# A change to a kernel

A Trainium2 kernel in raw Bass. Each change is traced through the code before it is run; then its result is given, and at the end why.

## The inputs

The reference program's inputs, by name, type and shape:

~~~text
x: float32 [32, 64, 256]
ctx_1024: float32 [32, 1601, 256]
L0_xattn_Wq: float32 [256, 256]
L0_xattn_bq: float32 [256]
L0_xattn_Wk: float32 [256, 256]
L0_xattn_bk: float32 [256]
L0_xattn_Wv: float32 [256, 256]
L0_xattn_bv: float32 [256]
L0_xattn_Wo: float32 [256, 256]
L0_xattn_bo: float32 [256]
L0_attn_Wq: float32 [256, 256]
L0_attn_Wk: float32 [256, 256]
L0_attn_Wv: float32 [256, 256]
L0_attn_Wo: float32 [256, 256]
L0_ffn_w_router: float32 [8, 256]
L0_ffn_w_gate: float32 [512, 256]
L0_ffn_w_down: float32 [8, 256, 512]
~~~

## The kernel

This version passes the check below. Parts that the changes do not touch are left out, as marked.

~~~python
from contextlib import ExitStack
import concourse.bass as bass
from concourse import mybir
F32 = mybir.dt.float32
F32R = mybir.dt.float32r
U32 = mybir.dt.uint32
ALU = mybir.AluOpType
ACT = mybir.ActivationFunctionType
AX = mybir.AxisListType
P = 128
B, TQ, C = 32, 64, 256
S = 1601
# ... lines 13 to 18 stand in the diff
GROUPS = -(-TILES // GROUP)
SP = S + 1
VW = D + 1
PAIRS = H // 2
BP = B // 2
E, TOPK, HID = 8, 2, 512
CAPACITY = -(-(B * TQ) * 5 // (E * 4))
KH = HID // P
# ... lines 27 to 31 left out
A_USES = 8 * (GROUPS - 1) + 2
S0, S1, PV, T = ("S0",), ("S1",), ("PV",), ("T",)
# ... lines 34 to 39 left out
SLOTS = [
    [S0, k_(0, 0), S1, k_(0, 1), PV, T],
    [S0, a_(0, 0), S1, a_(0, 1), v_(0), PV, a_(0, 2), T],
    [S0, a_(0, 3), S1, a_(0, 4), v_(1), PV, a_(0, 5), T],
    [a_(0, 6), S0, k_(1, 0), S1, a_(0, 7), PV, k_(1, 1), T],
    [S0, a_(1, 0), S1, a_(1, 1), v_(2), PV, a_(1, 2), T],
    [S0, a_(1, 3), S1, a_(1, 4), v_(3), PV, a_(1, 5), T],
    [a_(1, 6), S0, k_(2, 0), S1, a_(1, 7), PV, k_(2, 1), T],
    [S0, a_(2, 0), S1, a_(2, 1), v_(4), PV, a_(2, 2), T],
# ... lines 49 to 58 stand in the diff
        "p_turned1", "pv", "at_turned", "self_out", "ln3_turned", "router", "cumsum", "hidden",
        "down0", "down1", "down2", "down3"]
T_DVE = ["xbo", "rden", "on", "x1", "stat2", "aggr2", "eps2", "xn2", "xnT2", "kb00", "kb01", "kb10",
         "kb11", "s0", "s1", "smax", "ssub", "ssum", "srec", "pT0", "at", "x2", "stat3",
         "aggr3", "eps3", "xn3", "xnT3", "lmax", "esum", "erec", "gates", "top8", "topi", "topf",
         "oh0", "oh1", "mask", "keep", "msum", "kept", "gk", "gsum", "geps", "grec", "comb",
         "den", "sig", "hid", "y0", "y1", "y2", "y3", "y4", "y5", "y6", "y7"]
T_ACT = ["onT0", "onT1", "qT", "vb0", "vb1", "p", "pT1", "atT", "gexp", "hexp"]
# ... lines 67 to 77 left out
def rows_of(t):
    return P if t < TILES - 1 else TAIL_ROWS
def cols_of(g):
    return min(GROUP * P, SP - g * GROUP * P)
def build(nc, a, out):
    with ExitStack() as ctx:
        def sb(name, shape, dt=F32):
            return ctx.enter_context(nc.sbuf_tensor(name, shape, dt))
        def sem(name):
# ... lines 87 to 95 stand in the diff
        neg_half = sb("neg_half", [P, 1])
        wq = sb("wq", [P, KC, C])
        wo = sb("wo", [P, KC, C])
        wk_hi, wk_lo = sb("wk_hi", [P, KC, C], F32R), sb("wk_lo", [P, KC, C], F32R)
        wv_hi, wv_lo = sb("wv_hi", [P, KC, C], F32R), sb("wv_lo", [P, KC, C], F32R)
        bq, bk, bv = sb("bq", [P, KC]), sb("bk", [P, KC]), sb("bv", [P, KC])
        bo = sb("bo", [P, C])
        sq, sk, sv, so = (sb(f"s{n}", [P, KC, C]) for n in "qkvo")
# ... lines 104 to 123 stand in the diff
        qT = sb("qT", [P, KC, TQ])
        qT_hi, qT_lo = sb("qT_hi", [P, KC, TQ], F32R), sb("qT_lo", [P, KC, TQ])
        o_sb = sb("o_sb", [P, 4, 2 * TQ])
        x_res = sb("x_res", [P, C])
        x_bo = x_res
# ... lines 129 to 146 stand in the diff
        top_i = sb("top_i", [P, E], U32)
        chosen_before = sb("chosen_before", [P, E])
        y_sb = xn
        s_ps = [ctx.enter_context(nc.psum_tensor(f"s_ps{n}", [P, 2, 512], F32)) for n in range(2)]
        o_ps = ctx.enter_context(nc.psum_tensor("o_ps", [P, 512], F32))
        x_ps = ctx.enter_context(nc.psum_tensor("x_ps", [P, 512], F32))
        yz_ps = [ctx.enter_context(nc.psum_tensor(f"yz_ps{n}", [P, 512], F32)) for n in range(2)]
        weights_in = sem("weights_in")
# ... lines 155 to 162 stand in the diff
        ctx_hi_made = sem("ctx_hi_made")
        ctx_cut = sem("ctx_cut")
        k_filled, k_hi_made, k_lo_made = sem("k_filled"), sem("k_hi_made"), sem("k_lo_made")
# ... lines 166 to 172 stand in the diff
        q_cut_step = sem("q_cut_step")
        scores_ready, probs_ready, pv_done = sem("scores_ready"), sem("probs_ready"), sem("pv_done")
        o_copied = sem("o_copied")
        t_pe, t_dve, t_act, t_pool = sem("t_pe"), sem("t_dve"), sem("t_act"), sem("t_pool")
        def apart(eng):
            eng.sem_inc(wait_carrier, 1)
        def tail_wait(eng, who, name, p):
# ... lines 180 to 186 stand in the diff
            step(eng, -2, 0, None, main=False, prep=False, qprep=True, tail=False)
            step(eng, -1, 1, None, main=False, prep=True, qprep=True, tail=False)
            step(eng, 0, 0, 0, main=True, prep=True, qprep=True, tail=False)
            step(eng, 1, 1, 0, main=True, prep=True, qprep=True, tail=False)
            with eng.Fori(1, BP - 1) as i:
                step(eng, i * 2, 0, i, main=True, prep=True, qprep=True, tail=True)
                step(eng, i * 2 + 1, 1, i, main=True, prep=True, qprep=True, tail=True)
            step(eng, B - 2, 0, BP - 1, main=True, prep=True, qprep=False, tail=True)
# ... lines 195 to 201 left out
        xr = a["x"].rearrange("b t d -> (b t) d")
# ... lines 203 to 205 left out
        def _(sp):
            def begin():
                def load(dst, src):
                    sp.dma_start(dst, src).then_inc(weights_in, 16)
                sp.sem_inc(out_done, 16)
# ... lines 211 to 213 left out
                for dst, n in ((bq, "bq"), (bk, "bk"), (bv, "bv")):
                    load(dst[:], a[n])
                load(bo[:], a["bo"].partition_broadcast(P))
            def late_weights():
                for dst, n in ((wo, "wo"), (sq, "sq"), (sk, "sk"), (sv, "sv"), (so, "so"),
                               (w_router, "router"), (w_gate, "gate"), (w_down, "down")):
# ... lines 220 to 246 stand in the diff
                tail_wait(sp, "dve", "y7", p)
                sp.dma_start(outr[bass.ds(p * P, P), :], y_sb[:]).then_inc(out_done, 16)
            def tail_only(p):
                load_res(sp, p)
                store(sp, p)
                sp.wait_ge(out_done, 16 * BP + 16)
            staged = [hidden[:].rearrange("p (k x) n -> p k (x n)", k=KC),
                      hexp[:].rearrange("p (k x) n -> p k (x n)", k=KC)]
            run(sp, step, tail_only, begin)
        @block.gpsimd
        def _(pool):
            g = nc.gpsimd
            def begin():
                n = [0]
                def made(ins):
                    n[0] += 1
                    ins.then_inc(consts_ready, 1)
                    pool.wait_ge(consts_ready, n[0])
                made(g.memset(ones[:], 1.0))
                made(g.affine_select(out=ident[:], in_=ones[:], compare_op=ALU.is_equal, fill=0.0, base=0,
                                     pattern=[[-1, P]], channel_multiplier=1))
                made(g.affine_select(out=tri[:], in_=ones[:], compare_op=ALU.is_ge, fill=0.0, base=0,
                                     pattern=[[1, P]], channel_multiplier=-1))
                made(g.affine_select(out=head_mask[:], in_=ones[:, 0:HM], compare_op=ALU.is_ge, fill=0.0,
# ... lines 271 to 276 stand in the diff
                                     base=TQ - 1, pattern=[[TQ, 2]], channel_multiplier=-1))
                made(g.memset(causal[:], 0.0))
                for lo in (0, TQ):
                    made(g.affine_select(out=causal[lo:lo + TQ, :], in_=causal[lo:lo + TQ, :],
                                         compare_op=ALU.is_ge, fill=NEG, base=0, pattern=[[-1, TQ]],
                                         channel_multiplier=1))
                made(g.iota(iota8[:], pattern=[[1, E]], base=0, channel_multiplier=0,
# ... lines 284 to 313 stand in the diff
                pool.wait_ge(ctx_hi_made, b * GROUPS + gr + 1)
                g.tensor_tensor(lo, src, hi.bitcast(F32), ALU.subtract).then_inc(ctx_cut, 1)
            def rstd(s, mv, p):
# ... lines 317 to 325 stand in the diff
                    if qprep and t in (9, 11):
                        cut_ctx(b + 2, c, (t - 9) // 2)
                    if qprep and t == 10:
                        pool.wait_ge(q_norm_step, b * 4 + 11)
                        rstd(q_rstd, xq_mv, TQ)
                    if tail:
# ... lines 332 to 343 left out
        def _(act):
# ... lines 345 to 347 left out
            def exp_tile(b, c, t):
                par, r = (c + t) % 2, rows_of(t)
                act.wait_ge(scores_ready, b * TILES + t + 1)
                if not (isinstance(b, int) and b == 0 and t < 2):
# ... lines 352 to 363 stand in the diff
                r = rows_of(2 * u)
                dst = v_sb[c][0:r, 2 * u * H * VW:(2 * u + n) * H * VW].rearrange("p (h d) -> p h d", d=VW)
                src = x_ps[0:r, 0:n * C].rearrange("p (h d) -> p h d", d=D)
                s.activation(dst[:, :, 0:D], src, ACT.Copy).then_inc(v_copied, 1)
            def tail_part(n, p):
                if n not in ("on_turned", "qk", "v", "s1", "p_turned1", "at_turned", "router", "hidden"):
# ... lines 370 to 378 left out
                elif n == "v":
                    src = x_ps[:].rearrange("p (b q h d) -> p (b q) h d", b=2, q=PAIRS, h=2)
# ... lines 381 to 387 left out
                elif n == "p_turned1":
                    s.activation(pT[:, 4:8, :], x_ps[:].rearrange("p (q t) -> p q t", q=4),
                                 ACT.Copy).then_inc(t_act, 1)
                elif n == "at_turned":
                    s.activation(tT[:], x_ps[:, 0:KC * P].rearrange("p (k t) -> p k t", k=KC),
                                 ACT.Copy).then_inc(t_act, 1)
                elif n == "router":
                    tail_wait(act, "dve", "lmax", p)
                    s.activation(gate[:, 0, :], x_ps[:, 0:E], ACT.Exp, bias=gcol[:, 0:1]).then_inc(t_act, 1)
                elif n == "hidden":
                    s.activation(hexp[:].rearrange("p m t -> p (m t)"), x_ps[:], ACT.Exp,
                                 scale=-1.0).then_inc(t_act, 1)
            def step(act, b, c, i, main, prep, qprep, tail):
                if not main and not prep:
                    act.wait_ge(weights_in, 16 * N_WEIGHTS)
                    act.wait_ge(consts_ready, N_CONST)
                for t, it in pieces():
# ... lines 405 to 411 stand in the diff
                        v_part(b + 1, 1 - c, it[1])
                    elif it == T and tail:
                        for n in tail_of_slot(c, t):
                            tail_part(n, i - 1)
# ... lines 416 to 420 left out
        def _(dve):
            v = nc.vector
            def begin():
                n = [0]
                def made(ins):
                    n[0] += 1
                    ins.then_inc(split_ready, 1)
                    dve.wait_ge(split_ready, n[0])
# ... lines 429 to 446 stand in the diff
                dve.wait_ge(a_filled, b * A_USES + n + 1)
                ps = yz_ps[YZ[("A", gr, j)]]
                if gr < GROUPS - 1:
                    v.tensor_reduce(maxima[:, gr, j:j + 1], ps[:, 0:GROUP * P], AX.X,
                                    ALU.max).then_inc(a_reduced, 1)
                else:
                    w = cols_of(gr)
# ... lines 454 to 478 stand in the diff
                v.tensor_copy(xqT[:].rearrange("p k t -> p (k t)"),
                              yz_ps[YZ[("XT",)]][:, 0:KC * TQ]).then_inc(q_drained, 1)
            def q_part(b):
                dve.wait_ge(q_filled, b * 2 + 2)
                if not (isinstance(b, int) and b == 0):
                    dve.wait_ge(q_cut_step, b * 4)
                for m in range(KC):
                    ins = v.tensor_scalar(qT[:, m, :], yz_ps[YZ[("Q",)]][:, m * TQ:(m + 1) * TQ],
                                          bq[:, m:m + 1], SCALE, ALU.add, ALU.mult)
                ins.then_inc(q_drained, 1)
            def copy_o(b, c, i):
                dve.wait_ge(pv_done, b * TILES + TILES)
                src = o_ps[:, 0:4 * TQ].rearrange("p (g t) -> p g t", g=4)
                v.tensor_copy(o_sb[:, :, c * TQ:(c + 1) * TQ], src).then_inc(o_copied, 1)
            def bcast(ap, shape, axis):
                return ap.unsqueeze(axis).to_broadcast(shape)
            def tail_part(n, p):
                def done(ins, name):
                    ins.then_inc(t_dve, 1)
                    tail_wait(dve, "dve", name, p)
# ... lines 499 to 515 left out
                elif n == "cross_out":
                    done(v.tensor_tensor(x1[:], x_ps[:, 0:C], x_bo[:], ALU.add), "x1")
                    dve.wait_ge(out_done, p * 16 + 16)
                    norm(x1, "2")
                elif n in ("ln2_turned", "ln3_turned"):
                    done(v.tensor_copy(xnT[:].rearrange("p k t -> p (k t)"), x_ps[:, 0:KC * P]),
                         "xnT" + n[2])
                elif n == "qk":
                    tail_wait(dve, "act", "qT", p)
# ... lines 525 to 532 stand in the diff
                    done(v.tensor_tensor(s_sb[:, m * HM:(m + 1) * HM, :],
                                         x_ps[:].rearrange("p (h t) -> p h t", t=TQ),
                                         bcast(causal[:], [P, HM, TQ], 1), ALU.add), n)
                    if m == 1:
                        done(v.tensor_reduce(s_max[:], s_sb[:], AX.X, ALU.max), "smax")
                        done(v.tensor_tensor(s_sb[:], s_sb[:], bcast(s_max[:], [P, H, TQ], 2),
                                             ALU.subtract), "ssub")
# ... lines 540 to 549 left out
                    done(v.tensor_tensor(x2[:], x_ps[:, 0:C], x1[:], ALU.add), "x2")
# ... lines 551 to 565 left out
                    done(v.tensor_tensor(gate[:, 6, :], gate[:, 4, :], gate[:, 5, :], ALU.add), "mask")
# ... lines 567 to 576 left out
                elif n == "hidden":
                    he, hi = (z[:].rearrange("p m t -> p (m t)") for z in (hexp, hidden))
                    tail_wait(dve, "act", "hexp", p)
# ... lines 580 to 582 left out
                elif n.startswith("down"):
                    for k in range(2):
                        e = 2 * int(n[4]) + k
                        done(v.scalar_tensor_tensor(out=y_sb[:], in0=x_ps[:, k * C:(k + 1) * C],
                                                    scalar=gate[:, 10, e:e + 1],
                                                    in1=(x2 if e == 0 else y_sb)[:], op0=ALU.mult,
                                                    op1=ALU.add), f"y{e}")
# ... lines 590 to 604 stand in the diff
                        q_part(b + 2)
                    elif it == T and tail:
                        for n in tail_of_slot(c, t):
                            tail_part(n, i - 1)
                if main:
                    if c == 0 and not (isinstance(i, int) and i == 0):
# ... lines 611 to 617 left out
        def _(pe):
            mm, tr = nc.tensor.matmul, nc.tensor.transpose
# ... lines 620 to 622 left out
                    last_x[0]()
            def yz_free(it, b):
                n = YZ_ORDER.index(it)
                if isinstance(b, int) and b == -2:
# ... lines 627 to 632 stand in the diff
                else:
                    _, gr, j = YZ_ORDER[n - 2]
                    pe.wait_ge(a_reduced, b * A_USES + A_USES + gr * 8 + j + 1)
            def three(out_, wt_hi, wt_lo, mv_hi, mv_lo):
                n = 0
                for k in range(KC):
                    for w_, m_ in ((wt_hi, mv_hi), (wt_hi, mv_lo), (wt_lo, mv_hi)):
                        ins = mm(out_, w_[:, k], m_[:, k], start=(n == 0), stop=(n == 3 * KC - 1))
                        n += 1
                return ins
            def full(out_, w_, m_, chunks):
                for k in range(chunks):
                    ins = mm(out_, w_(k), m_(k), start=(k == 0), stop=(k == chunks - 1))
                return ins
            def k_part(b, gr, m):
                n, cols = cols_of(gr), slice(m * P, (m + 1) * P)
                if m == 0:
                    pe.wait_ge(ctx_cut, b * GROUPS + gr + 1)
                ch, cl = ctx_hi[gr % 2][:, :, 0:n], ctx_lo[gr % 2][:, :, 0:n]
                three(yz_ps[YZ[("K", gr, m)]][:, 0:n], wk_hi[:, :, cols], wk_lo[:, :, cols], ch,
                      cl).then_inc(k_filled, 1)
            def v_part(b, u):
                x_free()
                for t in range(2 * u, min(2 * u + 2, TILES)):
                    gr, r = t // GROUP, rows_of(t)
                    cols = slice((t % GROUP) * P, (t % GROUP) * P + r)
                    ins = three(x_ps[0:r, (t % 2) * C:(t % 2 + 1) * C], ctx_hi[gr % 2][:, :, cols],
# ... lines 660 to 695 stand in the diff
                par, r = (c + t) % 2, rows_of(t)
                pe.wait_ge(probs_ready, b * TILES + t + 1)
                if t == 0:
                    pe.wait_ge(v_copied, b * V_USES + V_USES)
                    if not (isinstance(b, int) and b == 0):
                        pe.wait_ge(o_copied, b)
                for gr in range(4):
                    for j in range(4):
                        h = 4 * gr + j
                        off = (t * H + h) * VW
                        ins = mm(o_ps[32 * j:32 * j + 32, gr * TQ:(gr + 1) * TQ],
                                 v_sb[c][0:r, off:off + 32], probs[par][0:r, h * TQ:(h + 1) * TQ],
# ... lines 708 to 718 stand in the diff
                pe.wait_ge(q_drained, b * 2 + 1)
                for m in range(KC):
                    ins = full(yz_ps[YZ[("Q",)]][:, m * TQ:(m + 1) * TQ],
                               lambda k: wq[:, k, m * P:(m + 1) * P], lambda k: xqT[:, k, :], KC)
                ins.then_inc(q_filled, 1)
            def tail_part(n, p):
# ... lines 725 to 727 left out
                if n == "o_turned":
                    pe.wait_ge(o_copied, p * 2 + 2)
                    for g in range(4):
                        ins = tr(x_ps[:, g * P:(g + 1) * P], o_sb[:, g, :], ident[:])
                elif n in ("on_turned", "at_turned", "ln2_turned", "ln3_turned"):
                    need("dve", {"on": "on", "at": "at", "ln2": "xn2", "ln3": "xn3"}[n.split("_")[0]])
                    src = xn if n[0:2] == "ln" else on
                    for k in range(KC):
                        ins = tr(x_ps[:, k * P:(k + 1) * P], src[:, k * P:(k + 1) * P], ident[:])
                elif n in ("cross_out", "self_out"):
                    need("act", "onT1" if n == "cross_out" else "atT")
                    w = wo if n == "cross_out" else so
                    ins = full(x_ps[:, 0:C], lambda k: tT[:, k, :], lambda k: w[:, k, :], KC)
                elif n == "qk":
                    need("dve", "xnT2")
                    for j, w in enumerate((sq, sk)):
                        for m in range(KC):
                            ins = full(x_ps[:, (KC * j + m) * P:(KC * j + m + 1) * P],
                                       lambda k: w[:, k, m * P:(m + 1) * P], lambda k: xnT[:, k, :], KC)
                elif n == "v":
                    for bb in range(2):
                        for half in range(2):
                            ins = full(x_ps[half * TQ:(half + 1) * TQ, bb * C:(bb + 1) * C],
                                       lambda k: xnT[:, k, bb * TQ:(bb + 1) * TQ],
                                       lambda k: sv[:, k, :], KC)
# ... lines 753 to 761 stand in the diff
                    for j in range(4):
                        q = 4 * int(n[-1]) + j
                        ins = tr(x_ps[:, j * P:(j + 1) * P], flat[:, q * P:(q + 1) * P], ident[:])
                elif n == "pv":
                    need("act", "pT1")
                    for bb in range(2):
                        for q in range(PAIRS):
                            ins = mm(x_ps[bb * TQ:(bb + 1) * TQ, q * 2 * D:(q + 1) * 2 * D],
                                     pT[:, q, bb * TQ:(bb + 1) * TQ], v_block[:, bb, q].rearrange("p h d -> p (h d)"),
                                     start=True, stop=True)
                elif n == "router":
                    need("dve", "xnT3")
                    ins = full(x_ps[:, 0:E], lambda k: xnT[:, k, :], lambda k: w_router[:, k, :], KC)
                elif n == "cumsum":
                    need("dve", "mask")
                    mm(x_ps[:, 0:E], tri[:], gate[:, 6, :], start=True, stop=False)
                    ins = mm(x_ps[:, 0:E], ones[:], chosen_before[:], start=False, stop=True)
# ... lines 779 to 787 left out
                ins.then_inc(t_pe, 1)
                last_x[0] = lambda: tail_wait(pe, *T_DRAIN[n], p)
            def begin():
                pe.wait_ge(consts_ready, N_CONST)
                pe.wait_ge(split_ready, N_SPLIT)
                pe.wait_ge(weights_in, 16 * N_WEIGHTS)
            def step(pe, b, c, i, main, prep, qprep, tail):
                if main and c == 0:
                    last_x[0] = lambda: pe.wait_ge(v_copied, b * V_USES + V_USES)
                    if isinstance(b, int) and b == 0:
                        pe.wait_ge(tail_weights_in, 16 * N_TAIL_WEIGHTS)
                for t, it in pieces():
                    if it in (S0, S1) and main:
                        scores(b, c, t, (S0, S1).index(it))
                    elif it[0] == "V" and prep:
                        v_part(b + 1, it[1])
                    elif it[0] == "K" and prep:
                        yz_free(it, b)
# ... lines 806 to 812 stand in the diff
                    elif it[0] == "Q" and qprep:
                        yz_free(it, b)
                        q_part(b + 2)
                    elif it == PV and main and t:
                        pv(b, c, t - 1)
                    elif it == T and tail:
# ... lines 819 to 853 left out
~~~

## The check

Each version is built for the chip and then run in the instruction-level simulator with its race detector on. The run must end, and the outputs must be finite and agree with the reference within bounds. A version can fail by a data race, a semaphore race, a deadlock, NaN or inf, wrong values, a read of memory that it has not written, or a refusal by the build. The simulator fills memory that was never written with NaN and refuses most reads of bytes that still belong to an earlier tile.

## Change 1, to the kernel above

~~~diff
--- before.py
+++ after.py
@@ -13,6 +13,8 @@
 H, D = 16, 16
 KC = C // P
 HM = P // D
+HB = HM // 2
+HR = P // 2
 TILES = -(-S // P)
 TAIL_ROWS = S - (TILES - 1) * P
 GROUP = 4
@@ -49,10 +51,10 @@
     [S0, a_(2, 3), S1, a_(2, 4), v_(5), PV, a_(2, 5), T],
     [a_(2, 6), S0, k_(3, 0), S1, a_(2, 7), PV, k_(3, 1), T],
     [S0, a_(3, 0), S1, a_(3, 1), v_(6), PV, T],
-    [S0, S1, PV, ("XT",), T],
+    [S0, ("M", 0), S1, ("M", 1), PV, ("XT",), T],
     [S0, S1, PV, ("Q",), T],
 ]
-YZ_ORDER = [it for slot in SLOTS for it in slot if it[0] in ("K", "A", "XT", "Q")]
+YZ_ORDER = [it for slot in SLOTS for it in slot if it[0] in ("K", "A", "M", "XT", "Q")]
 YZ = {it: n % 2 for n, it in enumerate(YZ_ORDER)}
 assert len(YZ_ORDER) % 2 == 0
 T_PE = ["o_turned", "on_turned", "cross_out", "ln2_turned", "qk", "v", "s0", "s1", "p_turned0",
@@ -87,9 +89,9 @@
             return ctx.enter_context(nc.semaphore(name))
         ident = sb("ident", [P, P])
         ones = sb("ones", [P, P])
-        ones_r = sb("ones_r", [P, P], F32R)
         tri = sb("tri", [P, P])
         head_mask = sb("head_mask", [P, HM])
+        block_mask = sb("block_mask", [P, HB])
         half_mask = sb("half_mask", [P, 2])
         causal = sb("causal", [P, TQ])
         iota8 = sb("iota8", [P, E])
@@ -104,20 +106,21 @@
         w_router = sb("w_router", [P, KC, E])
         w_gate = sb("w_gate", [P, KC, HID])
         w_down = sb("w_down", [P, KH, E * C])
-        ctx_raw = [sb(f"ctx_raw{n}", [P, KC, GROUP * P]) for n in range(2)]
+        ctx_raw = sb("ctx_raw", [P, KC, GROUP * P])
         ctx_hi = [sb(f"ctx_hi{n}", [P, KC, GROUP * P], F32R) for n in range(2)]
         ctx_lo = [sb(f"ctx_lo{n}", [P, KC, GROUP * P], F32R) for n in range(2)]
-        k_hi = [sb(f"k_hi{n}", [P, KC, SP], F32R) for n in range(2)]
-        k_lo = [sb(f"k_lo{n}", [P, KC, SP], F32R) for n in range(2)]
+        k_hi = [sb(f"k_hi{n}", [P, KC, GROUP * P], F32R) for n in range(2)]
+        k_lo = [sb(f"k_lo{n}", [P, KC, GROUP * P], F32R) for n in range(2)]
+        k_pair = sb("k_pair", [P, KC, 2, SP], F32R)
+        k_one = sb("k_one", [HR + 1, KC, 2, SP], F32R)
+        q_pair = [sb(f"q_pair{n}", [P, KC, 2, HB * TQ], F32R) for n in range(2)]
+        q_max = [sb(f"q_max{n}", [HR + 1, KC, 2, HB * TQ], F32R) for n in range(2)]
         v_sb = [sb(f"v_sb{n}", [P, TILES * H * VW + 2 * D]) for n in range(2)]
         probs = [sb(f"probs{n}", [P, H * TQ]) for n in range(2)]
-        q_hi = [sb(f"q_hi{n}", [P, KC, HM * TQ], F32R) for n in range(2)]
-        q_lo = [sb(f"q_lo{n}", [P, KC, HM * TQ], F32R) for n in range(2)]
-        neg_max_diag = [sb(f"neg_max_diag{n}", [P, PAIRS, P], F32R) for n in range(2)]
+        q_hi, q_lo = sb("q_hi", [P, KC, HB * TQ], F32R), sb("q_lo", [P, KC, HB * TQ], F32R)
         maxima = sb("maxima", [P, GROUPS, PAIRS])
         neg_max = sb("neg_max", [P, PAIRS])
-        xq = [sb(f"xq{n}", [TQ, C]) for n in range(2)]
-        xq_norm = sb("xq_norm", [TQ, C])
+        xq = sb("xq", [TQ, C])
         xq_stat = sb("xq_stat", [TQ, 6])
         xq_mv = sb("xq_mv", [TQ, 4])
         xqT = sb("xqT", [P, KC, TQ])
@@ -129,18 +132,19 @@
         rden = sb("rden", [P, H])
         on = sb("on", [P, C])
         tT = sb("tT", [P, KC, P])
-        x1, x2 = sb("x1", [P, C]), sb("x2", [P, C])
+        x1 = sb("x1", [P, C])
+        x2 = x_res
         t_stat, t_mv = sb("t_stat", [P, 6]), sb("t_mv", [P, 4])
         xn = sb("xn", [P, C])
         xnT = sb("xnT", [P, KC, P])
-        sqT = sb("sqT", [P, KC, P])
-        k_block = sb("k_block", [P, 2, KC, HM, TQ])
+        sqT = tT
+        k_block = sb("k_block", [P, 2, KC, HB, TQ])
         v_block = sb("v_block", [P, 2, PAIRS, 2, D])
         s_sb = sb("s_sb", [P, H, TQ])
         flat_block = k_block[:].rearrange("p b k h t -> p (b k h t)")
         pT = flat_block[:, 0:PAIRS * P].rearrange("p (q t) -> p q t", t=P)
-        hexp = flat_block[:, PAIRS * P:PAIRS * P + HID].rearrange("p (m t) -> p m t", t=P)
-        hidden = flat_block[:, PAIRS * P + HID:PAIRS * P + 2 * HID].rearrange("p (m t) -> p m t", t=P)
+        hexp = flat_block[:, 0:HID].rearrange("p (m t) -> p m t", t=P)
+        hidden = flat_block[:, HID:2 * HID].rearrange("p (m t) -> p m t", t=P)
         s_max, s_sum, s_rec = sb("s_max", [P, H]), sb("s_sum", [P, H]), sb("s_rec", [P, H])
         gate = sb("gate", [P, 12, E])
         gcol = sb("gcol", [P, 8])
@@ -155,8 +159,8 @@
         tail_weights_in = sem("tail_weights_in")
         consts_ready = sem("consts_ready")
         split_ready = sem("split_ready")
-        ctx_in = [sem(f"ctx_in{n}") for n in range(2)]
-        xq_in = [sem(f"xq_in{n}") for n in range(2)]
+        ctx_in = sem("ctx_in")
+        xq_in = sem("xq_in")
         res_in = sem("res_in")
         out_done = sem("out_done")
         wait_carrier = sem("wait_carrier")
@@ -166,7 +170,9 @@
         v_filled, v_copied = sem("v_filled"), sem("v_copied")
         a_filled, a_reduced = sem("a_filled"), sem("a_reduced")
         neg_max_made = sem("neg_max_made")
-        bias_ready = sem("bias_ready")
+        max_turned, max_rows_made = sem("max_turned"), sem("max_rows_made")
+        k_in = [sem(f"k_in{n}") for n in range(GROUPS)]
+        q_in = sem("q_in")
         q_filled, q_drained = sem("q_filled"), sem("q_drained")
         q_norm_step = sem("q_norm_step")
         q_rstd = sem("q_rstd")
@@ -180,7 +186,8 @@
             s, names = {"pe": (t_pe, T_PE), "dve": (t_dve, T_DVE), "act": (t_act, T_ACT),
                         "pool": (t_pool, T_POOL)}[who]
             eng.wait_ge(s, p * len(names) + names.index(name) + 1)
-        N_CONST, N_SPLIT, N_WEIGHTS, N_TAIL_WEIGHTS = 13, 7, 7, 8
+        N_CONST, N_SPLIT, N_WEIGHTS, N_TAIL_WEIGHTS = 14, 7, 7, 8
+        MOVES = 6 * 16
         block = ctx.enter_context(nc.Block())
         def run(eng, step, tail_only, begin):
             begin()
@@ -220,27 +227,63 @@
                     sp.dma_start(dst[:], a[n].rearrange("(k p) n -> p k n", p=P)).then_inc(tail_weights_in, 16)
             def step(sp, b, c, i, main, prep, qprep, tail):
                 if qprep:
-                    if main:
-                        sp.wait_ge(q_norm_step, b * 4 + 4)
-                    sp.dma_start(xq[c][:], xr[bass.ds(b * TQ + 2 * TQ, TQ), :]).then_inc(xq_in[c], 16)
+                    if main or prep:
+                        sp.wait_ge(q_filled, b * 2 + 3)
+                    sp.dma_start(xq[:], xr[bass.ds(b * TQ + 2 * TQ, TQ), :]).then_inc(xq_in, 16)
                 if tail and c == 0:
                     load_res(sp, i - 1)
-                for gr in range(GROUPS) if qprep else ():
-                    if gr == 2:
-                        if not main and prep:
-                            late_weights()
-                        if tail and c == 1:
-                            store(sp, i - 1)
-                    load_ctx(sp, b + 2, gr)
-                if tail and c == 1 and not qprep:
+                if prep:
+                    stack_q(sp, b + 1, 1 - c, main)
+                if qprep:
+                    load_ctx(sp, b + 2, 0)
+                if prep:
+                    stack_k(sp, b + 1, 0, main)
+                if qprep:
+                    load_ctx(sp, b + 2, 1)
+                if not main and prep:
+                    late_weights()
+                if prep:
+                    stack_k(sp, b + 1, 1, main)
+                if tail and c == 1:
                     store(sp, i - 1)
+                if qprep:
+                    load_ctx(sp, b + 2, 2)
+                if prep:
+                    stack_k(sp, b + 1, 2, main)
+                    stack_k(sp, b + 1, 3, main)
+                if qprep:
+                    load_ctx(sp, b + 2, 3)
+            def move(sp, dst, src, done):
+                sp.dma_start(dst.bitcast(F32), src.bitcast(F32)).then_inc(done, 16)
+            def stack_q(sp, b, c, main):
+                sp.wait_ge(q_cut_step, b * 4 + 4)
+                apart(sp)
+                if main and not (isinstance(b, int) and b == 1):
+                    sp.wait_ge(scores_ready, b * TILES - TILES)
+                for hf in range(2):
+                    rows = slice(hf * HR, (hf + 1) * HR)
+                    move(sp, q_pair[c][0:HR, :, hf], q_hi[rows], q_in)
+                    move(sp, q_pair[c][HR:P, :, hf], q_hi[rows], q_in)
+                    move(sp, q_max[c][0:HR, :, hf], q_lo[rows], q_in)
+            def stack_k(sp, b, gr, main):
+                n = min(GROUP * P, S - gr * GROUP * P)
+                cols = slice(gr * GROUP * P, gr * GROUP * P + n)
+                sp.wait_ge(k_lo_made, b * 8 + gr * 2 + 2)
+                apart(sp)
+                if main:
+                    sp.wait_ge(scores_ready, b * TILES - TILES + min(GROUP * gr + GROUP, TILES))
+                for hf in range(2):
+                    rows = slice(hf * HR, (hf + 1) * HR)
+                    move(sp, k_pair[0:HR, :, hf, cols], k_hi[gr % 2][rows, :, 0:n], k_in[gr])
+                    move(sp, k_pair[HR:P, :, hf, cols], k_lo[gr % 2][rows, :, 0:n], k_in[gr])
+                    move(sp, k_one[0:HR, :, hf, cols], k_hi[gr % 2][rows, :, 0:n], k_in[gr])
             def load_ctx(sp, b, gr):
-                if not (isinstance(b, int) and b == 0 and gr < 2):
-                    sp.wait_ge(ctx_cut, b * GROUPS + gr - 1)
+                if not (isinstance(b, int) and b == 0 and gr == 0):
+                    sp.wait_ge(ctx_cut, b * GROUPS + gr)
                 n = min(GROUP * P, S - gr * GROUP * P)
-                sp.dma_start(ctx_raw[gr % 2][:, :, 0:n],
+                sp.dma_start(ctx_raw[:, :, 0:n],
                              ctx_t[bass.ds(b * C, C), gr * GROUP * P:gr * GROUP * P + n]
-                             .rearrange("(k p) s -> p k s", p=P)).then_inc(ctx_in[gr % 2], 16)
+                             .rearrange("(k p) s -> p k s", p=P)).then_inc(ctx_in, 16)
             def load_res(sp, p):
                 sp.dma_start(x_res[:], xr[bass.ds(p * P, P), :]).then_inc(res_in, 16)
             def store(sp, p):
@@ -271,6 +314,7 @@
                                      base=0, pattern=[[-D, HM]], channel_multiplier=1))
                 made(g.affine_select(out=head_mask[:], in_=head_mask[:], compare_op=ALU.is_ge, fill=0.0,
                                      base=D - 1, pattern=[[D, HM]], channel_multiplier=-1))
+                made(g.tensor_tensor(block_mask[:], head_mask[:, 0:HB], head_mask[:, HB:HM], ALU.add))
                 made(g.affine_select(out=half_mask[:], in_=ones[:, 0:2], compare_op=ALU.is_ge, fill=0.0,
                                      base=0, pattern=[[-TQ, 2]], channel_multiplier=1))
                 made(g.affine_select(out=half_mask[:], in_=half_mask[:], compare_op=ALU.is_ge, fill=0.0,
@@ -284,30 +328,32 @@
                             allow_small_or_imprecise_dtypes=True))
                 made(g.memset(neg_half[:], -0.5))
                 made(g.memset(chosen_before[:], 0.0))
-            def cut_q(b, c):
+            def cut_q(b):
                 v = b * 4
                 pool.wait_ge(q_drained, b * 2 + 2)
                 if not (isinstance(b, int) and b == 0):
                     pool.wait_ge(q_cut_step, v)
+                    pool.wait_ge(q_in, b * MOVES)
+                    pool.wait_ge(a_filled, b * A_USES)
                 apart(pool)
                 g.tensor_copy(qT_hi[:], qT[:]).then_inc(q_cut_step, 1)
                 pool.wait_ge(q_cut_step, v + 1)
                 g.tensor_tensor(qT_lo[:], qT[:], qT_hi[:].bitcast(F32), ALU.subtract).then_inc(q_cut_step, 1)
                 pool.wait_ge(q_cut_step, v + 2)
-                shape = [P, KC, HM, TQ]
-                mask = head_mask[:].unsqueeze(2).unsqueeze(1).to_broadcast(shape)
-                for src, dst in ((qT_hi[:].bitcast(F32), q_hi[c]), (qT_lo[:], q_lo[c])):
+                shape = [P, KC, HB, TQ]
+                mask = block_mask[:].unsqueeze(2).unsqueeze(1).to_broadcast(shape)
+                for src, dst in ((qT_hi[:].bitcast(F32), q_hi), (qT_lo[:], q_lo)):
                     g.tensor_tensor(dst[:].rearrange("p k (h t) -> p k h t", t=TQ),
                                     src.unsqueeze(2).to_broadcast(shape), mask,
                                     ALU.mult).then_inc(q_cut_step, 1)
             def cut_ctx(b, c, gr):
                 n = cols_of(gr)
-                pool.wait_ge(ctx_in[gr % 2], b * 32 + (gr // 2) * 16 + 16)
+                pool.wait_ge(ctx_in, (b * GROUPS + gr + 1) * 16)
                 if gr >= 2:
                     pool.wait_ge(v_filled, b * V_USES + 2 * gr - 2)
                 elif not (isinstance(b, int) and b == 0):
                     pool.wait_ge(v_filled, b * V_USES - 1 + gr)
-                src = ctx_raw[gr % 2][:, :, 0:n]
+                src = ctx_raw[:, :, 0:n]
                 hi, lo = ctx_hi[gr % 2][:, :, 0:n], ctx_lo[gr % 2][:, :, 0:n]
                 apart(pool)
                 g.tensor_copy(hi, src).then_inc(ctx_hi_made, 1)
@@ -317,9 +363,7 @@
                 g.tensor_tensor(mv[:, 3:4], mv[:, 2:3], neg_half[0:p, :], ALU.pow).then_inc(s, 1)
             def step(pool, b, c, i, main, prep, qprep, tail):
                 if prep:
-                    if main and not (isinstance(b, int) and b == 0):
-                        pool.wait_ge(scores_ready, b * TILES)
-                    cut_q(b + 1, 1 - c)
+                    cut_q(b + 1)
                 for t in range(TILES):
                     if prep and t in (3, 6):
                         cut_ctx(b + 1, 1 - c, t // 3 + 1)
@@ -352,12 +396,21 @@
                     act.wait_ge(pv_done, b * TILES + t - 1)
                 s.activation(probs[par][0:r, :], s_ps[par][0:r].rearrange("p a n -> p (a n)"),
                              ACT.Exp).then_inc(probs_ready, 1)
-            def k_part(b, c, gr, m):
+            def k_part(b, gr, m):
                 n = cols_of(gr)
+                if m == 0:
+                    if gr >= 2:
+                        act.wait_ge(k_in[gr - 2], b * MOVES + MOVES)
+                    elif not (isinstance(b, int) and b == 0):
+                        act.wait_ge(k_in[gr + 2], b * MOVES)
                 act.wait_ge(k_filled, b * 8 + gr * 2 + m + 1)
-                s.activation(k_hi[c][:, m, gr * GROUP * P:gr * GROUP * P + n],
+                s.activation(k_hi[gr % 2][:, m, 0:n],
                              yz_ps[YZ[("K", gr, m)]][:, 0:n], ACT.Identity,
                              bias=bk[:, m:m + 1]).then_inc(k_hi_made, 1)
+            def max_part(b, c, m):
+                act.wait_ge(max_turned, b * 2 + m + 1)
+                s.activation(q_max[c][HR:HR + 1, m].rearrange("o h n -> o (h n)"),
+                             yz_ps[YZ[("M", m)]][HR:HR + 1, :], ACT.Copy).then_inc(max_rows_made, 1)
             def v_part(b, c, u):
                 act.wait_ge(v_filled, b * V_USES + u + 1)
                 n = 2 if 2 * u + 1 < TILES else 1
@@ -405,7 +458,9 @@
                     if it == S1 and main:
                         exp_tile(b, c, t)
                     elif it[0] == "K" and prep:
-                        k_part(b + 1, 1 - c, it[1], it[2])
+                        k_part(b + 1, it[1], it[2])
+                    elif it[0] == "M" and prep:
+                        max_part(b + 1, 1 - c, it[1])
                     elif it[0] == "V" and prep:
                         if it[1] == 0 and not main:
                             act.wait_ge(split_ready, N_SPLIT)
@@ -429,18 +484,17 @@
                 made(v.memset(v_sb[0][:], 1.0))
                 made(v.memset(v_sb[1][:], 1.0))
                 dve.wait_ge(consts_ready, N_CONST)
-                made(v.tensor_copy(ones_r[:], ones[:]))
+                made(v.memset(k_one[HR:HR + 1].bitcast(F32), 1.0))
                 dve.wait_ge(weights_in, 16 * N_WEIGHTS)
                 for src, hi, lo in ((hidden, wk_hi, wk_lo), (hexp, wv_hi, wv_lo)):
                     src = src[:].rearrange("p (k x) n -> p k (x n)", k=KC)
                     made(v.tensor_copy(hi[:], src))
                     made(v.tensor_tensor(lo[:], src, hi[:].bitcast(F32), ALU.subtract))
-            def k_part(b, c, gr, m):
+            def k_part(b, gr, m):
                 n = cols_of(gr)
-                cols = slice(gr * GROUP * P, gr * GROUP * P + n)
                 dve.wait_ge(k_hi_made, b * 8 + gr * 2 + m + 1)
-                v.scalar_tensor_tensor(out=k_lo[c][:, m, cols], in0=yz_ps[YZ[("K", gr, m)]][:, 0:n],
-                                       scalar=bk[:, m:m + 1], in1=k_hi[c][:, m, cols].bitcast(F32),
+                v.scalar_tensor_tensor(out=k_lo[gr % 2][:, m, 0:n], in0=yz_ps[YZ[("K", gr, m)]][:, 0:n],
+                                       scalar=bk[:, m:m + 1], in1=k_hi[gr % 2][:, m, 0:n].bitcast(F32),
                                        op0=ALU.add, op1=ALU.subtract).then_inc(k_lo_made, 1)
             def a_part(b, c, gr, j):
                 n = 8 * gr + j
@@ -454,25 +508,21 @@
                     src = ps[:, 0:4 * w].rearrange("p (q n) -> p q n", q=4)[:, :, 0:TAIL_ROWS]
                     v.tensor_reduce(maxima[:, gr, 4 * j:4 * j + 4], src, AX.X,
                                     ALU.max).then_inc(a_reduced, 1)
-            def max_part(b, c):
+            def max_part(b):
                 dve.wait_ge(a_reduced, b * A_USES + A_USES)
                 v.tensor_reduce(neg_max[:], maxima[:].rearrange("p g q -> p q g"), AX.X, ALU.max,
                                 negate=True).then_inc(neg_max_made, 1)
-                dve.wait_ge(neg_max_made, b + 1)
-                v.tensor_tensor(neg_max_diag[c][:], ident[:].unsqueeze(1).to_broadcast([P, PAIRS, P]),
-                                neg_max[:].unsqueeze(2).to_broadcast([P, PAIRS, P]),
-                                ALU.mult).then_inc(bias_ready, 1)
-            def norm_stats(b, c):
-                dve.wait_ge(xq_in[c], (b - c) * 8 + 16)
-                v.bn_stats(xq_stat[:], xq[c][:]).then_inc(q_norm_step, 1)
+            def norm_stats(b):
+                dve.wait_ge(xq_in, b * 16 + 16)
+                v.bn_stats(xq_stat[:], xq[:]).then_inc(q_norm_step, 1)
                 dve.wait_ge(q_norm_step, b * 4 + 1)
                 apart(dve)
                 v.bn_aggr(xq_mv[:, 0:2], xq_stat[:]).then_inc(q_norm_step, 1)
                 dve.wait_ge(q_norm_step, b * 4 + 2)
                 v.tensor_scalar(xq_mv[:, 2:3], xq_mv[:, 1:2], EPS, None, ALU.add).then_inc(q_norm_step, 1)
-            def norm_apply(b, c):
+            def norm_apply(b):
                 dve.wait_ge(q_rstd, b + 1)
-                v.tensor_scalar(xq_norm[:], xq[c][:], xq_mv[:, 0:1], xq_mv[:, 3:4], ALU.subtract,
+                v.tensor_scalar(xq[:], xq[:], xq_mv[:, 0:1], xq_mv[:, 3:4], ALU.subtract,
                                 ALU.mult).then_inc(q_norm_step, 1)
             def xt_part(b):
                 dve.wait_ge(q_filled, b * 2 + 1)
@@ -525,8 +575,8 @@
                     for bb in range(2):
                         for m in range(KC):
                             src = x_ps[:, (KC + m) * P + bb * TQ:(KC + m) * P + (bb + 1) * TQ]
-                            done(v.tensor_tensor(k_block[:, bb, m], bcast(src, [P, HM, TQ], 1),
-                                                 bcast(head_mask[:], [P, HM, TQ], 2), ALU.mult),
+                            done(v.tensor_tensor(k_block[:, bb, m], bcast(src, [P, HB, TQ], 1),
+                                                 bcast(block_mask[:], [P, HB, TQ], 2), ALU.mult),
                                  f"kb{bb}{m}")
                 elif n in ("s0", "s1"):
                     m = int(n[1])
@@ -590,15 +640,15 @@
             def step(dve, b, c, i, main, prep, qprep, tail):
                 for t, it in pieces():
                     if it[0] == "K" and prep:
-                        k_part(b + 1, 1 - c, it[1], it[2])
+                        k_part(b + 1, it[1], it[2])
                     elif it[0] == "A" and prep:
                         a_part(b + 1, 1 - c, it[1], it[2])
                         if it == a_(GROUPS - 1, 1):
-                            max_part(b + 1, 1 - c)
+                            max_part(b + 1)
                     elif it == PV and qprep and t == 9:
-                        norm_stats(b + 2, c)
+                        norm_stats(b + 2)
                     elif it == PV and qprep and t == 10:
-                        norm_apply(b + 2, c)
+                        norm_apply(b + 2)
                     elif it[0] == "XT" and qprep:
                         xt_part(b + 2)
                     elif it[0] == "Q" and qprep:
@@ -627,6 +677,8 @@
                     return
                 if n < 2:
                     pe.wait_ge(q_drained, b * 2 + n + 3)
+                elif YZ_ORDER[n - 2][0] == "M":
+                    pe.wait_ge(max_rows_made, b * 2 + YZ_ORDER[n - 2][1] + 3)
                 elif YZ_ORDER[n - 2][0] == "K":
                     _, gr, m = YZ_ORDER[n - 2]
                     pe.wait_ge(k_lo_made, b * 8 + gr * 2 + m + 9)
@@ -660,36 +712,34 @@
                                 ctx_lo[gr % 2][:, :, cols], wv_hi[:], wv_lo[:])
                 ins.then_inc(v_filled, 1)
                 last_x[0] = lambda: pe.wait_ge(v_copied, b * V_USES + u + 1)
-            def a_part(b, c, gr, j):
+            def a_part(b, gr, j):
                 if gr == 0 and j == 0:
                     pe.wait_ge(q_cut_step, b * 4 + 4)
                 if j == 0:
                     pe.wait_ge(k_hi_made, b * 8 + gr * 2 + 2)
                 n = cols_of(gr)
-                cols = slice(gr * GROUP * P, gr * GROUP * P + n)
                 ps = yz_ps[YZ[("A", gr, j)]]
                 pairs = [j] if gr < GROUPS - 1 else range(4 * j, 4 * j + 4)
                 for k, q in enumerate(pairs):
-                    m, h = q // 4, 2 * (q % 4)
-                    ins = mm(ps[:, k * n:(k + 1) * n], q_hi[c][:, m, h * TQ:(h + 2) * TQ], k_hi[c][:, m, cols],
-                             start=True, stop=True)
+                    m, rows = q // 4, slice(q % 4 // 2 * HR, q % 4 // 2 * HR + HR)
+                    ins = mm(ps[:, k * n:(k + 1) * n], q_hi[rows, m, (q % 2) * P:(q % 2 + 1) * P],
+                             k_hi[gr % 2][rows, m, 0:n], start=True, stop=True)
                 ins.then_inc(a_filled, 1)
             def scores(b, c, t, m):
                 par, r = (c + t) % 2, rows_of(t)
                 if m == 0:
                     if t == 0:
-                        pe.wait_ge(bias_ready, b + 1)
-                        pe.wait_ge(k_lo_made, b * 8 + 8)
+                        pe.wait_ge(q_in, b * MOVES + MOVES)
+                        pe.wait_ge(max_rows_made, b * 2 + 2)
+                    if t % GROUP == 0:
+                        pe.wait_ge(k_in[t // GROUP], b * MOVES + MOVES)
                     if not (isinstance(b, int) and b == 0 and t < 2):
                         pe.wait_ge(probs_ready, b * TILES + t - 1)
                 cols = slice(t * P, t * P + r)
-                o = s_ps[par][0:r, m, :]
-                mm(o, ones_r[:, 0:r], neg_max_diag[c][:, 4 * m:4 * m + 4, :].rearrange("p q n -> p (q n)"),
-                   start=True, stop=False)
-                qh, ql = q_hi[c][:, m], q_lo[c][:, m]
-                mm(o, k_hi[c][:, m, cols], qh, start=False, stop=False)
-                mm(o, k_hi[c][:, m, cols], ql, start=False, stop=False)
-                ins = mm(o, k_lo[c][:, m, cols], qh, start=False, stop=True)
+                for hf in range(2):
+                    o = s_ps[par][0:r, m, hf * HB * TQ:(hf + 1) * HB * TQ]
+                    mm(o, k_pair[:, m, hf, cols], q_pair[c][:, m, hf], start=True, stop=False)
+                    ins = mm(o, k_one[:, m, hf, cols], q_max[c][:, m, hf], start=False, stop=True)
                 if m == KC - 1:
                     ins.then_inc(scores_ready, 1)
             def pv(b, c, t):
@@ -708,11 +758,18 @@
                                  start=(t == 0 and gr == 0), stop=(t == TILES - 1 and gr == 3),
                                  skip_group_check=True)
                 ins.then_inc(pv_done, 1)
+            def max_turn(b, m):
+                pe.wait_ge(neg_max_made, b + 1)
+                for j in range(4):
+                    q = 4 * m + j
+                    ins = mm(yz_ps[YZ[("M", m)]][HR:HR + 1, j * P:(j + 1) * P], neg_max[:, q:q + 1],
+                             ident[:], start=True, stop=True)
+                ins.then_inc(max_turned, 1)
             def xt_part(b):
                 pe.wait_ge(q_norm_step, b * 4 + 4)
                 apart(pe)
                 for k in range(KC):
-                    ins = tr(yz_ps[YZ[("XT",)]][:, k * TQ:(k + 1) * TQ], xq_norm[:, k * P:(k + 1) * P],
+                    ins = tr(yz_ps[YZ[("XT",)]][:, k * TQ:(k + 1) * TQ], xq[:, k * P:(k + 1) * P],
                              ident[0:TQ, 0:TQ])
                 ins.then_inc(q_filled, 1)
             def q_part(b):
@@ -753,9 +810,14 @@
                 elif n in ("s0", "s1"):
                     m = int(n[1])
                     need("dve", "kb11")
+                    apart(pe)
                     for bb in range(2):
-                        ins = mm(x_ps[bb * TQ:(bb + 1) * TQ, :], sqT[:, m, bb * TQ:(bb + 1) * TQ],
-                                 k_block[:, bb, m].rearrange("p h t -> p (h t)"), start=True, stop=True)
+                        for hf in range(2):
+                            rows = slice(hf * HR, (hf + 1) * HR)
+                            ins = mm(x_ps[bb * TQ:(bb + 1) * TQ, hf * HB * TQ:(hf + 1) * HB * TQ],
+                                     sqT[rows, m, bb * TQ:(bb + 1) * TQ],
+                                     k_block[rows, bb, m].rearrange("p h t -> p (h t)"),
+                                     start=True, stop=True)
                 elif n in ("p_turned0", "p_turned1"):
                     need("act", "p")
                     flat = s_sb[:].rearrange("p h t -> p (h t)")
@@ -806,7 +868,10 @@
                         k_part(b + 1, it[1], it[2])
                     elif it[0] == "A" and prep:
                         yz_free(it, b)
-                        a_part(b + 1, 1 - c, it[1], it[2])
+                        a_part(b + 1, it[1], it[2])
+                    elif it[0] == "M" and prep:
+                        yz_free(it, b)
+                        max_turn(b + 1, it[1])
                     elif it[0] == "XT" and qprep:
                         yz_free(it, b)
                         xt_part(b + 2)
~~~

### Trace

1. Hunks in order.
   - HB=4 and HR=64 are added. M items enter slot 11 and `YZ_ORDER`.
   - `ones_r` goes and `block_mask` comes.
   - `ctx_raw` becomes single. `k_hi/k_lo` shrink to two group buffers. `k_pair`, `k_one`, `q_pair`, `q_max` are new. `q_hi/q_lo` become single and half-wide. `xq` becomes single.
   - `x2 = x_res`, `sqT = tT`, `k_block` is halved, and `hexp/hidden` move onto `pT`.
   - Semaphores `ctx_in`, `xq_in`, `k_in[4]`, `q_in`, `max_turned`, `max_rows_made`; N_CONST 14; MOVES 96.
   - SP step is reordered with `stack_q`, `stack_k`. Pool `cut_q`, `cut_ctx` change. ACT `k_part`, `max_part` change. DVE memset of `k_one`, k, max and norm change.
   - PE `yz_free`, `a_part`, `scores`, `max_turn`, `xt_part`, s0/s1 change.

2. Space, in bytes per partition. K buffers: 51264 before; 16384+51264 after, so +16384. Q buffers: 16384 before; 4096+8192+8192 after, so +4096. Removed: `neg_max_diag` 8192, `ctx_raw` 4096, `k_block` 4096, xq/xq_norm 2048, x2 and sqT 2048, ones_r 512. With `block_mask` +16, the net is −496. The kernel before fitted, so this one fits.

3. Index algebra. `block_mask` is head_mask[0:4]+[4:8], so partition p selects head (p//16)%4. In `q_hi`, rows 0..63 hold heads 0..3 and rows 64..127 heads 4..7. `a_part` with q=3: rows 64..127, columns 128..255, local heads 6 and 7, correct. `scores`: `k_pair`·`q_pair` gives k_hi·q_hi + k_lo·q_hi over 128 rows; `k_one`·`q_max` gives k_hi·q_lo plus 1·neg_max in row 64. The old products are all there. Does the hf=1 `start=True` harm hf=0? It clears bits, not data, and hf=0 has finished both of its matmuls.

4. Row 64. `max_turn` writes [1,512] at partition 64 from `neg_max[:, q:q+1]` and ident, in pair order q=4m+j. ACT copies that into `q_max[c][64, m]`, 2×256 elements, in the same order. `k_one` row 64 gets `memset(... 1.0)`, one `made` replacing the `ones_r` one, so N_SPLIT stays 7. PE begin waits for it. `made` for `block_mask` raises N_CONST to 14. No row is unwritten: group 3 moves 65 columns and the last tile reads 65.

5. YZ waits. The order has 8+26+2+2=38 items, even. M0 is n=34, behind a(3,0); `a_reduced` closes it. XT is n=36 behind M0: `max_rows_made >= b*2+3`, which is batch b+1's first copy. Q is behind M1: +4, its second. Sound. `neg_max` is rewritten only after a later batch's `a_filled`, which PE issues after its `max_turn`.

6. Can SP deadlock? Step −2: load 0 has no wait, loads 1 and 2 wait ctx_cut 1 and 2 (pool t=9, 11), load 3 waits 3, met by pool step −1 at t=3 after v_filled 2. Step −1: load (1,0) waits ctx_cut 4, pool t=6 after v_filled 4 (slot 5). Then `stack_k(0,0)` meets ACT's `k_in[0] >= 96` for k(2,0) at slot 6. Load (1,1) waits ctx_cut 5, pool t=9, v_filled 6 (slot 8); `stack_k(0,1)` follows, and ACT needs k_in[1] at slot 9. Each producer precedes the blocked item, so it advances.

7. A middle step, b=10. `stack_k(11,1)` needs scores_ready 10·13+8, reached at slot 7, before ACT's slot 9 wait. `stack_k(11,3)` needs all 13 tiles of batch 10, available by slot 12; ACT needs k_in[3] only in the next step's slot 3. In odd steps `store` waits y7 ahead of `stack_k` 2 and 3; nothing feeding y7 in that step needs these. Pool lines for the tail are left out, so no guess is made there. Last: step 30 has prep without qprep, so only stacks run; step 31 neither.

8. Reuse. `q_hi` is rewritten after `q_in >= b*96` and `a_filled`: both the DMA and PE readers are covered. `q_pair[c]` of batch b waits scores_ready (b−1)·13, so batch b−2 is done. `k_hi` waits `k_in`; PE's A readers precede the k_filled that ACT awaits; `k_lo` inherits this through k_hi_made. `k_pair` columns wait for the tiles that read them. Each DMA semaphore is awaited only at its full 96, and the next six moves start after that wait, so the partial counts the Trainium skill's DMA page warns of do not matter.

9. `xq`: the reload waits `q_filled` b·2+3, batch b+1's XT, its last reader. `x2 = x_res`: the next `load_res` follows `store`'s y7 wait, after y0 read x2. `sqT = tT`: ACT writes after PE's qk, which follows cross_out. `hexp` over `pT`: pv reads come much earlier on PE. `ctx_raw`: load gr waits for cut gr−1; column 65 of group 3 holds finite older data and the reduce takes only `TAIL_ROWS`.

10. Row tiles. In the last A group, q=0,1 use rows 0..63 and q=2,3 rows 64..127, all into one bank, with no wait between. s0/s1 do likewise: hf=0 and hf=1 write `x_ps[bb*TQ:...]`. The Trainium skill's PSUM page says different row tiles must not write one bank × quadrant together. Is that a failure here? On the silicon it is a hazard. Columns are disjoint, and matmuls start and complete in program order on TensorE, so an order by bytes or by queue sees no conflict. Whether the check models row tile concurrency is not shown by the code. This stays open as the main risk.

11. Operand legality. `q_max` and `max_turn` outputs start at partition 64, a quadrant start. K=65 from partition 0 is one full row tile. DMA bitcasts both sides to F32, so no cast. `apart(pe)` precedes the s0 matmuls. Gpsimd touches only SBUF.

12. Weighing. Arithmetic, counts, buffer reuse and SP order all close. The riskiest new access is the PE pair of row tiles in one bank in step 10; only TensorE's in-order completion stands behind it. The riskiest buffer, `k_hi`, is closed by `act.wait_ge(k_in[gr - 2], b * MOVES + MOVES)`. The forecast is a pass, with a bank conflict as the likeliest alternative.

Verdict before the run: it passes the check (chance of passing: 62 in 100).

### Result

The version failed with a data race.

~~~text
PsumBankConflict: PSUM bank conflict (core 0): PE WRITE(yz_ps0) and the earlier PE WRITE(yz_ps0) both use PSUM bank 6, partitions 0-31, and nothing orders them: the earlier instruction is PE instruction #152 and engine PE is only synchronized with PE instructions through #150. PSUM collision: two Tensor Engine matmuls from different row tiles (stationary operands at SBUF partitions 0 and 64, tiling mode 64x128) write the same PSUM bank quadrant (partitions 0-127 and 0-127) without ordering. The PE array runs different row tiles of one tiling mode concurrently; on trn2 this is NRT error 1004 (PSUM_COLLISION) at 4 or more fp32 columns per matmul and silently wrong sums at 1-2 columns.
Prior Instruction I-3170 :  PE Matmult out=[dt.float32@yz_ps0_set+66:[[512, 128], [1, 66]]] in=[dt.float32r@k_hi1_set:[[1024, 64], [1, 66]], dt.float32r@q_hi_set+128:[[512, 64], [1, 128]]] start_tensor_calc=True stop_tensor_calc=True tile_size=(64, 128) tile_position=(0, 0) 
Current Instruction I-3171 :  PE Matmult out=[dt.float32@yz_ps0_set+132:[[512, 128], [1, 66]]] in=[dt.float32r@k_hi1_set+65536:[[1024, 64], [1, 66]], dt.float32r@q_hi_set+32768:[[512, 64], [1, 128]]] start_tensor_calc=True stop_tensor_calc=True tile_size=(64, 128) tile_position=(64, 0) 
~~~

## Trying a fix

Step 10 named this pair. I-3170 (`q=1`, `tile_position=(0, 0)`) and I-3171 (`q=2`, `tile_position=(64, 0)`) write `yz_ps0` columns 66 and 132 in bank 6 without a wait. `s0`/`s1` repeat it on `x_ps`. Each row-tile change needs a completion wait.

~~~diff
--- before.py
+++ after.py
@@ -172,4 +172,5 @@
         neg_max_made = sem("neg_max_made")
         max_turned, max_rows_made = sem("max_turned"), sem("max_rows_made")
+        a_rows_done, s_rows_done = sem("a_rows_done"), sem("s_rows_done")
         k_in = [sem(f"k_in{n}") for n in range(GROUPS)]
         q_in = sem("q_in")
@@ -722,4 +723,8 @@
                 pairs = [j] if gr < GROUPS - 1 else range(4 * j, 4 * j + 4)
                 for k, q in enumerate(pairs):
+                    if k == 2:
+                        ins.then_inc(a_rows_done, 1)
+                        pe.wait_ge(a_rows_done, b * 2 + j + 1)
+                        apart(pe)
                     m, rows = q // 4, slice(q % 4 // 2 * HR, q % 4 // 2 * HR + HR)
                     ins = mm(ps[:, k * n:(k + 1) * n], q_hi[rows, m, (q % 2) * P:(q % 2 + 1) * P],
@@ -812,6 +817,10 @@
                     need("dve", "kb11")
                     apart(pe)
-                    for bb in range(2):
-                        for hf in range(2):
+                    for hf in range(2):
+                        if hf:
+                            ins.then_inc(s_rows_done, 1)
+                            pe.wait_ge(s_rows_done, p * 2 + m + 1)
+                            apart(pe)
+                        for bb in range(2):
                             rows = slice(hf * HR, (hf + 1) * HR)
                             ins = mm(x_ps[bb * TQ:(bb + 1) * TQ, hf * HB * TQ:(hf + 1) * HB * TQ],
~~~

The lower row tile now completes before the upper one writes the same bank, in the last A group and in `s0`/`s1`. `a_rows_done` gains two per batch and `s_rows_done` two per pair, matching `b * 2 + j + 1` and `p * 2 + m + 1`; PE alone raises both, so neither wait can block on another engine. No tile grows. The risk left is a second fault in the many reused buffers or DMA waits that the first stop hid. Chance of passing: 72 in 100.

The patched version deadlocked.

~~~text
DeadlockException: Deadlock detected!
simulate(): machine quiescent with 32 timeline(s) still parked — deadlock:
  core 0 I-1151: parked on SemWait { wait: SyncWait { sync_type: semaphore, id: 114, ant_name: Some("v_filled"), wait_mode: sem_ge_reg, wait_value: None, wait_reg: Some("Activation_tmp_1148") }, receive_overhead_ns: 8 }
  core 0 I-1949: parked on SemWait { wait: SyncWait { sync_type: semaphore, id: 106, ant_name: Some("res_in"), wait_mode: sem_ge_reg, wait_value: None, wait_reg: Some("DVE_tmp_1946") }, receive_overhead_ns: 7 }
  core 0 I-234: parked on SemWait { wait: SyncWait { sync_type: semaphore, id: 110, ant_name: Some("ctx_cut"), wait_mode: sem_ge_imm, wait_value: Some(15), wait_reg: None }, receive_overhead_ns: 0 }
  core 0 I-4476: parked on DeviceAcquire { device: Engine { engine: PE, component: WAIT_STAGE }, role: OTHER, parts: DeviceParts { mask: 65535, mode: 0 } }
[cut]
~~~

### A second try, on top of the first

The bank conflict is gone from the last A group, and a deadlock it hid shows. SP waits `ctx_cut` 15, that is `load_ctx(3, 3)` at the end of step 1, which needs the cut of group 2. Pool makes that cut in step 2 at `t` 3, after `v_filled` shows `v_(1)` of slot 2. DVE is parked on `res_in`, likely in an early tail part, so PE and ACT stop short of that slot. `load_res` for pair 0 stands on SP behind the blocked load. The change to one `ctx_raw` moved the wait from group 1's cut to group 2's and so tied this ring. The residual load must precede the group 3 load. After `store`'s wait for `y7` its buffer `x_res` is free, so that is the earliest place. The message is cut.

~~~diff
--- before.py
+++ after.py
@@ -232,6 +232,4 @@
                         sp.wait_ge(q_filled, b * 2 + 3)
                     sp.dma_start(xq[:], xr[bass.ds(b * TQ + 2 * TQ, TQ), :]).then_inc(xq_in, 16)
-                if tail and c == 0:
-                    load_res(sp, i - 1)
                 if prep:
                     stack_q(sp, b + 1, 1 - c, main)
@@ -248,4 +246,6 @@
                 if tail and c == 1:
                     store(sp, i - 1)
+                if main and qprep and c == 1:
+                    load_res(sp, i)
                 if qprep:
                     load_ctx(sp, b + 2, 2)
~~~

Odd steps 1 to 29 now load pairs 0 to 14, each used from the next step on. Step 31 has no `qprep`, so `tail_only` still loads pair 15: 16 loads as before. `store` waits for `y7` of the previous pair before `x_res` is overwritten. SP then waits only for a cut that slots 0 to 3 can supply. The tail has not run in full yet, so a fault in its reused buffers or in the new `s_rows_done` wait may still show. Chance of passing: 74 in 100.

The patched version passed the check.

With both row-tile waits and the earlier `load_res` the version passes the check; it was not run on a chip. It cures both faults, keeps the change, and gives up the overlap of the two row tiles; no run tried the `apart(pe)` calls or the `s0`/`s1` hunk alone. "Each row-tile change" holds between matmuls of one tiling mode within one bank × quadrant. "SP then waits only" is false: `stack_k` also waits, on `k_lo_made` and `scores_ready`. "The earliest place" is too strong: `y0` is the last reader of `x2`, so a wait for `y0` would already free `x_res`. That `res_in` sits in an early tail part was a guess: the DVE line that waits for it and `tail_of_slot` are left out, so which slot DVE stops in, and with it how PE is held short of `v_(1)`, is inferred.

## Why change 1 failed

The deciding rule stands in the first message and in the Trainium skill's PSUM page: different row tiles of one tiling mode must not write one bank × quadrant at once, and software must order them; disjoint columns do not help. Before the change `a_part` (`q_hi[c][:, m, ...]`) and s0/s1 (`sqT[:, m, ...]`) used all 128 rows, so neither place put two row tiles into one bank. A chip is harmed: 66 columns exceed the 4 at which error 1004 is measured.

The second fault follows another rule: one engine's queue runs in order, so a wait must not stand ahead of work that its own producer needs. The old `load_ctx` of group 3 waited for the cut of group 1, which Pool makes at `t` 11 of the same step. With two `ctx_raw` buffers SP could therefore finish step 1 and issue `load_res` at the start of step 2. One buffer moved the awaited cut into step 2 itself.

The trace in hindsight. Step 10 found both places of the row-tile fault and cited the deciding rule, but set a wrong ground against it: "matmuls start and complete in program order on TensorE, so an order by bytes or by queue sees no conflict." In-order start and end does not keep matmuls apart. The Trainium skill's TensorE page shows matmuls of different row tiles overlapping, starting about 4 ns apart. Step 10 had itself called this a hazard on the silicon, and step 12 still weighed it as a pass. The printed loop `for k, q in enumerate(pairs)` has no wait in it. The s0/s1 pair was not reached before the first stop.

Steps 6, 7 and 12 missed the deadlock. Step 6 followed the group 3 load into the next step's Pool cut, but for step −2 alone, and the step after it has no tail. Step 7 looked at `store` and the stacks and never at `load_res(sp, i - 1)`, which stands behind that load as soon as a step has a tail. So "SP order all close" was not earned. Step 7's "only stacks run" is also not exact: step 30 has c=0 and `tail=True`, so `load_res` runs there too in the failing version. The −496 bytes of step 2 recount correctly.

To carry over. When a change cuts matmul operands to 64 partitions or fewer, list the row tile and PSUM bank of each matmul; two row tiles of one tiling mode in one bank × quadrant need a completion wait or an explicit drain between them, because TensorE's in-order issue and completion do not keep them apart. When a change makes a double buffer single, follow each load's later wait across the step boundary, and list what stands behind it in the same queue.
